# A change to a kernel

A Trainium2 kernel in raw Bass. Each change is traced through the code before it is run; then its result is given, and at the end why.

## The inputs

From the reference program:

~~~python
kernel_name = 'mk_flamingo_gated_d1_seqx_r8_e6acc1'
~~~

The reference program's inputs, by name, type and shape:

~~~text
x: float32 [16, 56, 128]
ctx_1024: float32 [16, 1500, 128]
mask_BxS2_bf1: bool [16, 1500]
g_xattn: float32 [1]
g_ffn: float32 [1]
L0_xattn_ln1_s: float32 [128]
L0_xattn_ln1_b: float32 [128]
L0_xattn_lnc_s: float32 [128]
L0_xattn_lnc_b: float32 [128]
L0_xattn_Wq: float32 [128, 1024]
L0_xattn_Wkv: float32 [128, 2048]
L0_xattn_null_kv: float32 [2, 64]
L0_xattn_Wo: float32 [1024, 128]
L0_xattn_lno_s: float32 [128]
L0_xattn_lno_b: float32 [128]
L0_ffn_wr: float32 [128, 8]
L0_ffn_br: float32 [8]
L0_ffn_w1: float32 [8, 128, 512]
L0_ffn_b1: float32 [8, 512]
L0_ffn_w2: float32 [8, 512, 128]
L0_ffn_b2: float32 [8, 128]
~~~

## The kernel

This version passes the check below. Parts that the changes do not touch are left out, as marked.

~~~python
import concourse.bass as bass
from concourse import mybir
from contextlib import ExitStack
def gated_cross_attention_moe_kernel(nc, x, ctx, mask, cols, rows, Wq, Wkv, Wo, wr, w1, b1, w2, b2,
                                     ident_f32, ident_f16, out):
    fp32, fp16 = mybir.dt.float32, mybir.dt.float16
    ALU = mybir.AluOpType
    ACT = mybir.ActivationFunctionType
    AX = mybir.AxisListType.X
    B, NQ, D = x.shape
    NKEY = ctx.shape[1]
    INNER = Wq.shape[1]
    H = 16
    DH = INNER // H
    NP = H // 2
    E, _, F = w1.shape
    FC = F // 128
    NC = 12
    CK = NKEY // NC
    R = H * NQ
    HR = R // 2
    RT = R // 128
# ... lines 23 to 28 stand in the diff
    GT = NT // 2
# ... lines 30 to 35 stand in the diff
    SHIFT = 10 * 0.6931471805599453
    MASKED = 60000.0
    MASK_BIAS = 1.0e37
# ... lines 39 to 41 left out
    r_dram = nc.dram_tensor("r_scratch", (2, R), fp32, kind="Internal").ap()
    es = ExitStack()
    with es:
        def sb(name, shape, dt=fp32):
            return es.enter_context(nc.sbuf_tensor(name, shape, dt))
        def sem(name):
            return es.enter_context(nc.semaphore(name))
        raw = sb("raw", [CK, 2, NC, D])
        zf = sb("zf", [CK, NC, D])
        z_hi = sb("z_hi", [128, 2, NC, D], fp16)
        z_lo = sb("z_lo", [128, 2, NC, D], fp16)
        zh, zl = z_hi[0:CK], z_lo[0:CK]
        zTh = sb("zTh", [D, 2, NC, 128], fp16)
        zTl = sb("zTl", [D, 2, NC, 128], fp16)
        qh = sb("qh", [D, 2, R], fp16)
# ... lines 57 to 62 left out
        mcol = sb("mcol", [CK, B, NC], fp16)
        mb = sb("mb", [CK, 2, NC])
        Af = sb("Af", [D, R])
        Rb = sb("Rb", [D, R])
# ... lines 67 to 73 left out
        st = sb("st", [CK, NC, 6])
        mu = sb("mu", [CK, NC])
        rs = sb("rs", [CK, NC])
        tmp1 = sb("tmp1", [CK, NC])
# ... lines 78 to 85 stand in the diff
        P07 = sb("P07", [128, 2, RT])
        S7 = sb("S7", [128, RT])
        tot7 = sb("tot7", [128, RT])
        R7 = sb("R7", [128, RT])
# ... lines 90 to 93 left out
        rowbias = sb("rowbias", [D, 1])
# ... lines 95 to 141 left out
        S = es.enter_context(nc.psum_tensor("S", [128, 4, 512], fp32))
        A = es.enter_context(nc.psum_tensor("A", [128, 2, 512], fp32))
        X = es.enter_context(nc.psum_tensor("X", [128, 2, 512], fp32))
# ... lines 145 to 157 left out
        s7_in = sem("s7_in")
        null_in = sem("null_in")
# ... lines 160 to 188 left out
        sim_done = sem("sim_done")
        hi_done = sem("hi_done")
        e_done = sem("e_done")
# ... lines 192 to 206 stand in the diff
        mt_ready = sem("mt_ready")
        slot_done = sem("slot_done")
        stats_done = sem("stats_done")
        zc_done = sem("zc_done")
        mb_done = sem("mb_done")
# ... lines 212 to 217 stand in the diff
        y_done = sem("y_done")
        wsplit = sem("wsplit")
        tanh_done = sem("tanh_done")
# ... lines 221 to 238 left out
        class Chain:
            def __init__(self, s, wait_ge):
                self.sem, self.wait_ge, self.base, self.n = s, wait_ge, 0, 0
            def wait(self):
                self.wait_ge(self.sem, self.base + self.n)
            def link(self, ins):
                ins.then_inc(self.sem, 1)
                self.n += 1
                self.wait()
        def waiter(eng, gate):
            def wait_ge(s, value):
                eng.wait_ge(s, value)
                if not isinstance(value, int):
                    eng.sem_inc(gate, 1)
# ... lines 253 to 256 left out
        EXPERTS_SPLIT = {0: (0, 1), 1: (2, 3), B - 2: (4, 5), B - 1: (6, 7)}
        EXPERTS_LOADED = {0: (2, 3), 1: (4, 5), B - 2: (6, 7)}
        def flags(b):
            return dict(main=b >= 0, prep=b + 1 < B, znext=b + 2 < B, load=b + 3 < B,
# ... lines 261 to 266 stand in the diff
        def iterate(eng, body, last):
            for b in (-1, 0, 1):
                body(b, b % 2, flags(b))
# ... lines 270 to 272 left out
            for b in range(last, B):
# ... lines 274 to 276 left out
        def _(sp):
            sp.dma_start(x_s[:, :, :], x_v).then_inc(ld_x, 16)
            sp.dma_start(Wq_s, Wq).then_inc(ld_wq, 16)
            sp.dma_start(raw[:, 0], ctx_v[0]).then_inc(ld_ctx[0], 16)
            sp.dma_start(Wkv_s[:, 0:INNER], Wkv[:, 0:INNER]).then_inc(ld_wk, 16)
            with nc.allow_non_contiguous_dma("the mask's 12-byte runs"):
                sp.dma_start(mask_s[:, :, :], mask.rearrange("b (p c) -> p b c", c=NC)).then_inc(ld_m, 16)
            sp.dma_start(Wkv_s[:, INNER:2 * INNER], Wkv[:, INNER:2 * INNER]).then_inc(ld_wv, 16)
            sp.dma_start(raw[:, 1], ctx_v[1]).then_inc(ld_ctx[1], 16)
            sp.dma_start(Wo_s[:, :, :], Wo.rearrange("(t p) n -> p t n", p=128)).then_inc(ld_wo, 16)
            sp.dma_start(rows_s[:, :], rows.partition_broadcast(TT)).then_inc(ld_f, 16)
            for dst, src in ((wr_s[:, :], wr), (b1_s[:, :], b1.rearrange("e (f p) -> (e f) p", p=128)),
                             (b2_s[:, :], b2)):
                sp.dma_start(dst, src).then_inc(ld_f, 16)
            def load_expert(e):
                if e >= 2:
                    sp.wait_ge(wsplit, e - 1)
                sp.dma_start(wst[:, e % 2, 0, :], w1[e]).then_inc(ld_we[e % 2], 16)
                sp.dma_start(wst[:, e % 2, 1, :].rearrange("p (f d) -> p f d", d=D),
                             w2[e].rearrange("(f p) d -> p f d", p=128)).then_inc(ld_we[e % 2], 16)
            load_expert(0)
            load_expert(1)
# ... lines 299 to 326 stand in the diff
                    wait_ge(r_out, 16 * b)
                    if f["b_ge2"]:
# ... lines 329 to 334 stand in the diff
                for e in f["wload"]:
                    load_expert(e)
            sp.wait_ge(split1_done, 1)
            turn(0, 0)
            sp.wait_ge(split2_done, 1)
            turn(0, 1)
            move_null(0, 0)
# ... lines 342 to 348 stand in the diff
            sp.wait_ge(r_out, 16 * b)
            sp.wait_ge(an_done, b - 1)
            sp.dma_start(Rb[:, :], r_dram[0:1, :].partition_broadcast(128)).then_inc(rb_in, 16)
            for g in range(NG):
                sp.wait_ge(fin_done, g + 1)
                sp.dma_start(out_v[:, g * GT:(g + 1) * GT, :], xn[:, g * GT:(g + 1) * GT, :]).then_inc(out_done, 16)
            sp.wait_ge(out_done, 16 * NG)
        @block.gpsimd
        def _(pool):
            wait_ge = waiter(pool, pool_gate)
            ch = Chain(pool_step, wait_ge)
            def ln_small(s, m, r, t1, t2, eps, done=None, gain=1.0):
# ... lines 361 to 366 left out
                ch.link(pool.tensor_tensor(t2, s[:, :, 2], s[:, :, 5], ALU.add))
                ch.link(pool.tensor_tensor(t2, t1, t2, ALU.add))
                ch.link(pool.tensor_scalar(t1, t2, gain / D, 0.0, ALU.mult, ALU.add))
                ins = pool.tensor_tensor(r, t1, mhalf[0:m.shape[0], 0:n], ALU.pow)
                ins.then_inc(done, 1) if done else ch.link(ins)
            def wide(v):
                return v.unsqueeze(2).broadcast_to([CK, NC, D])
            def znorm():
                ln_small(st[:, :, :], mu[:, :], rs[:, :], tmp1[:, :], tmp2[:, :], 1e-6)
            def centre(p):
                ins = pool.tensor_tensor(zf[:, :, :], raw[:, p], wide(mu[:, :]), ALU.subtract)
                ins.then_inc(zc_done, 1)
                return ins
# ... lines 380 to 389 stand in the diff
                    wait_ge(hi_done, n + 1)
                else:
                    ch.link(ins)
                pool.tensor_tensor(lo, z, hi, ALU.subtract).then_inc(done, 1)
            def normalise(u):
                ch.link(pool.tensor_tensor(An[:, :, :], Af[:, :].rearrange("d (h n) -> d h n", n=NQ),
# ... lines 396 to 401 stand in the diff
                ch.link(pool.tensor_scalar(w, w, W_SCALE, 0.0, ALU.mult, ALU.add))
# ... lines 403 to 409 stand in the diff
            for e in range(E):
                pool.memset(erow[:, e:e + 1], float(e - E))
            ch.link(pool.memset(rowmask[:, :], 1.0 / W_SCALE))
            ch.link(pool.memset(rowmask[0:1, :], 0.0))
            ch.link(pool.memset(rowbias[:, :], 0.0))
            ch.link(pool.memset(rowbias[0:1, :], -1.0))
# ... lines 416 to 422 left out
            pool.tensor_tensor(rs[:, :], tmp1[:, :], mhalf[0:CK, 0:NC], ALU.pow).then_inc(c0_rs, 1)
            def halves(i, cs):
                pool.wait_ge(xt_copied, i + 1)
                ch.link(pool.tensor_scalar(xTh[:, cs], xT[:, cs], 1.0, 0.0, ALU.mult, ALU.add))
                pool.tensor_tensor(xTl[:, cs], xT[:, cs], xTh[:, cs], ALU.subtract).then_inc(xhl_done, 1)
            halves(0, slice(0, GTOK))
# ... lines 429 to 455 stand in the diff
                if f["tail"]:
                    wait_ge(rb_in, 16 * b)
# ... lines 458 to 468 stand in the diff
            PER = 1 + LN_STEPS + 1 + 2 + 2
            body(-1, 1, flags(-1))
# ... lines 471 to 476 stand in the diff
            with pool.Fori(2, B - 3, 2) as i:
                ch.base, ch.n = PER * i - 2 * PER + n0, 0
                body(i, 0, STEADY[0])
                assert ch.n == PER
                body(i + 1, 1, STEADY[1])
                assert ch.n == 2 * PER
            ch.base, ch.n = 0, n0 + (B - 4) * PER
# ... lines 484 to 489 stand in the diff
            pool.wait_ge(x8_small, 4)
            ts = slice(GT, NT)
            y, x1, xn1 = y_s[:, ts, :], x_s[:, ts, :], xn[:, ts, :]
# ... lines 493 to 497 left out
            ch.link(pool.tensor_tensor(y, y, tiles(mu8[:, 0:GT]), ALU.subtract))
            ch.link(pool.tensor_tensor(y, y, tiles(rs8[:, 0:GT]), ALU.mult))
            ch.link(pool.tensor_tensor(y, y, features(lno_s), ALU.mult))
            ch.link(pool.tensor_tensor(y, y, features(lno_b), ALU.add))
            ch.link(pool.tensor_tensor(y, y, tiles(gates[:, 0:1].broadcast_to([TT, GT])), ALU.mult))
            pool.tensor_tensor(x1, x1, y, ALU.add).then_inc(x1_done, 1)
# ... lines 504 to 506 left out
            pool.tensor_tensor(xn1, xn1, tiles(rs8[:, 0:GT]), ALU.mult).then_inc(xt_in, 1)
            halves(3, slice(GTOK, NTOK))
        @block.scalar
        def _(act):
            act.dma_start(cols_s[:, :], cols).then_inc(ld_cols, 16)
            act.dma_start(idf[:, :], ident_f32).then_inc(ld_idf, 16)
            act.dma_start(idh[:, :], ident_f16).then_inc(ld_idh, 16)
            for s in range(6):
                dst = (WqT, WkT, WvT)[s // 2]
                act.wait_ge(wt_ready, s + 1)
                act.activation(dst[:, 4 * (s % 2):4 * (s % 2) + 4, :].rearrange("p t d -> p (t d)"),
                               X[:, s % 2, :], ACT.Copy,
                               scale=ATT_SCALE * W_SCALE if s < 2 else 1.0).then_inc(wt_copied, 1)
            def xt_copy(i, scale, bias):
                act.wait_ge(xt_ready, i + 1)
                act.activation(xT[:, (i % 2) * GTOK:(i % 2 + 1) * GTOK], (A[:, i] if i < 2 else X[:, 1])[:, 0:GTOK],
                               ACT.Identity, scale=scale, bias=bias).then_inc(xt_copied, 1)
# ... lines 524 to 526 left out
            for s in range(4):
                h0 = 8 * (s // 2) + s % 2
                act.wait_ge(g_ready, s + 1)
                act.activation(Gh[:, h0:h0 + 7:2, :], S[:, s, :].rearrange("p (t d) -> p t d", d=D),
                               ACT.Copy).then_inc(ghi_done, 1)
            def scores_of(c):
                return S[0:CK, 2 * (c % 2):2 * (c % 2) + 2, 0:HR]
            def exps(b, c, p):
                s = scores_of(c)
                act.wait_ge(sim_done, NC * b + c + 1)
                if not (isinstance(b, int) and NC * b + c < PB):
                    act.wait_ge(pv_done, NC * b + c + 1 - PB)
                if c == 0:
                    act.wait_ge(mb_done, b + 1)
                act.activation(s, s, ACT.Exp, bias=mb[:, p, c:c + 1]).then_inc(e_done, 1)
            def exps_hi(b, c):
                act.wait_ge(e_done, NC * b + c + 1)
                act.activation(Ph[:, c % PB, :].rearrange("p (a r) -> p a r", a=2), scores_of(c),
                               ACT.Copy).then_inc(hi_done, 1)
            def value_copy(k):
                h0 = 8 * (k // 2) + k % 2
                act.wait_ge(m_ready, k + 1)
                act.activation(M[:, h0:h0 + 7:2, :], A[:, k % 2, :].rearrange("p (t d) -> p t d", d=D),
                               ACT.Copy, scale=W_SCALE).then_inc(m_copied, 1)
            def queries(n, p, j):
                query_hi(n, p, j, X[:, j, 0:HR])
                if j == 0:
                    act.wait_ge(null_in, 16 * n)
                null_scores(j, X[0:1, j, 0:HR])
            def query_hi(n, p, j, bank):
                act.wait_ge(q_ready, 2 * n + j + 1)
# ... lines 558 to 565 stand in the diff
                    exp_slot = (f["main"] and c + 2 < NC) or (f["prep"] and c + 2 >= NC)
                    shifts_early = c == 9 and f["prep"] and f["main"]
                    queries_early = c >= 10 and f["znext"] and f["main"] and (f["y"] or c == 11)
                    if c == 11 and not f["main"]:
                        queries(b + 2, p, 1)
                    if exp_slot:
                        exps(*ahead(b, c), p if c + 2 < NC else np_)
                    if shifts_early:
                        shifts(nb, np_)
# ... lines 575 to 578 left out
                    if c == 9 and not f["main"]:
                        shifts(nb, np_)
                    if c == 10 and not f["main"]:
                        act.wait_ge(nv_ready, 1)
                        act.activation(NVb[:, :], A[0:TT, 0, 0:D], ACT.Copy).then_inc(m_copied, 1)
                        act.wait_ge(b1_ready, 1)
                        act.activation(b1T[:, :], A[:, 1, 0:E * FC], ACT.Copy).then_inc(b1_copied, 1)
                    if c == 10 and f["znext"] and not queries_early:
# ... lines 587 to 592 stand in the diff
                act.wait_ge(mt_ready, nb + 1)
                act.activation(qh[0:1, np_, :].rearrange("o (r t) -> o r t", t=RT),
                               X[0:1, :, :].rearrange("o a r -> o (a r)")[:, 0:R]
                               .rearrange("o (t r) -> o r t", t=RT), ACT.Copy).then_inc(slot_done, 1)
# ... lines 597 to 602 stand in the diff
            for j in range(2):
                null_scores(j, S[0:1, 2 + j, 0:HR])
            for k in range(1, 4):
# ... lines 606 to 611 left out
            with act.Fori(2, B - 3, 2) as i:
                body(i, 0, STEADY[0])
                body(i + 1, 1, STEADY[1])
            body(B - 2, 0, flags(B - 2))
            body(B - 1, 1, flags(B - 1))
            def hidden(g):
# ... lines 618 to 620 left out
                act.activation(s, s, ACT.Gelu, scale=1.0 / W_SCALE,
                               bias=b1T[:, FC * (n % E) + f:FC * (n % E) + f + 1]).then_inc(gf_done, 1)
# ... lines 623 to 625 left out
                act.activation(gh[:, n % 2, f, :], s, ACT.Copy).then_inc(gh_done, 1)
            def one_hot_copy(g):
                act.wait_ge(ohT_ready, g + 1)
                act.activation(onehT[:, g * GT:(g + 1) * GT, :].rearrange("e t n -> e (t n)"), X[0:E, 1, 0:GTOK],
                               ACT.Copy).then_inc(ohT_copied, 1)
            def bias2_copy(g):
# ... lines 632 to 634 left out
                act.activation(b2s[:, :, :].rearrange("p t d -> p (t d)"), X[0:TT, 1, :],
                               ACT.Copy).then_inc(b2_copied, 1)
# ... lines 637 to 649 left out
        def _(dve):
# ... lines 651 to 672 left out
            def mask_columns():
# ... lines 674 to 677 left out
                dve.tensor_scalar(mcol[:, :, :], maskf[:, :, :], 1.0 - MASKED, MASKED, ALU.mult,
                                  ALU.add).then_inc(mask_ready, 1)
            def g_low(s):
                h0 = 8 * (s // 2) + s % 2
                dve.wait_ge(ghi_done, s + 1)
                dve.tensor_tensor(Gl[:, h0:h0 + 7:2, :], S[:, s, :].rearrange("p (t d) -> p t d", d=D),
                                  Gh[:, h0:h0 + 7:2, :], ALU.subtract).then_inc(glo_done, 1)
            def halves():
                dve.wait_ge(xt_copied, 3)
                ch.link(dve.tensor_copy(xTh[:, 0:GTOK], xT[:, 0:GTOK]))
                dve.tensor_tensor(xTl[:, 0:GTOK], xT[:, 0:GTOK], xTh[:, 0:GTOK], ALU.subtract).then_inc(xhl_done, 1)
# ... lines 689 to 698 left out
            ch.link(dve.tensor_tensor(tmp2[:, :], tmp1[:, :], tmp2[:, :], ALU.add))
            dve.tensor_scalar(tmp1[:, :], tmp2[:, :], 1.0 / D, None, ALU.mult).then_inc(c0_var, 1)
            ch.link(dve.tensor_tensor(mu[:, :], st[:, :, 1], st[:, :, 4], ALU.add))
            ch.link(dve.tensor_scalar(mu[:, :], mu[:, :], 0.5, None, ALU.mult))
            apply_norm(0, xn[:, :, :], x_s[:, :, :], NT, xt_in)
            dve.wait_ge(wt_copied, 4)
            dve.tensor_scalar(WkT[:, :, 0], WkT[:, :, 0], -1.0, nk_c, ALU.mult, ALU.add).then_inc(fold_k, 1)
            dve.tensor_tensor(zf[:, :, :], raw[:, 0], wide12(mu[:, :]), ALU.subtract).then_inc(zc_done, 1)
            mask_columns()
            dve.wait_ge(wt_copied, 6)
            dve.tensor_scalar(WvT[:, :, 0], WvT[:, :, 0], nv_c, None, ALU.subtract).then_inc(fold_v, 1)
            dve.wait_ge(zc_done, 1)
            dve.wait_ge(c0_rs, 1)
# ... lines 712 to 720 stand in the diff
            for i in range(2, 4):
                g_low(i)
            dve.wait_ge(ld_ctx[1], 16)
            stats(st, raw[:, 1], NC, stats_done)
            def residual(step):
                ts = slice(0, GT)
                y = y_s[:, ts, :]
                if step == 0:
                    dve.wait_ge(x8_small, 2)
                    ch.link(dve.tensor_tensor(y, y, wide8(mu8[:, 0:GT], GT), ALU.subtract))
                if step == 1:
                    ch.link(dve.tensor_tensor(y, y, wide8(rs8[:, 0:GT], GT), ALU.mult))
# ... lines 733 to 741 left out
            def tokens():
# ... lines 743 to 745 left out
                dve.tensor_tensor(xn[:, ts, :], xn[:, ts, :], wide8(rs8[:, 0:GT], GT), ALU.mult).then_inc(xt_in, 1)
            def route(g):
# ... lines 748 to 751 left out
                dve.tensor_tensor(scg, X[0:TT, 1, 0:GT * E].rearrange("p (t e) -> p t e", e=E),
                                  br_r.unsqueeze(1).broadcast_to([TT, GT, E]), ALU.add).then_inc(sc_copied, 1)
                dve.wait_ge(sc_copied, g + 1)
                ch.link(dve.reduce_max(scm[:, ts], scg, AX))
                ch.link(dve.tensor_tensor(eq, scg, scm[:, ts].unsqueeze(2).broadcast_to([TT, GT, E]), ALU.is_equal))
                ch.link(dve.tensor_tensor(eq, eq, erow_w, ALU.mult))
                ch.link(dve.tensor_reduce(esel[:, ts], eq, AX, ALU.min))
                ch.link(dve.tensor_tensor(oh, erow_w, esel[:, ts].unsqueeze(2).broadcast_to([TT, GT, E]), ALU.is_equal))
                dve.tensor_scalar(onehs[:, ts, :], oh, 1.0 / W_SCALE, None, ALU.mult).then_inc(oneh_done, 1)
            def sub(b, c):
                k = c % PB
                dve.wait_ge(hi_done, NC * b + c + 1)
# ... lines 764 to 773 stand in the diff
                dst = y_s[:, :, :].rearrange("p t d -> p (t d)")
                lo_ = (b - 2) * (D // 2)
                v = dst[:, lo_:lo_ + D] if isinstance(b, int) else dst[:, bass.ds(lo_, D)]
                dve.scalar_tensor_tensor(v, X[0:TT, bank, 0:D], 1.0 / W_SCALE, NVb[:, :], ALU.mult,
                                         ALU.add).then_inc(y_done, 2)
            def queries(n, p, j, banks=X):
                dve.wait_ge(null_done, 2 * n + j + 1)
                dve.scalar_tensor_tensor(ql[:, p, j * HR:(j + 1) * HR], banks[:, j, 0:HR], rowmask[:, 0:1],
                                         qh[:, p, j * HR:(j + 1) * HR], ALU.mult,
                                         ALU.subtract).then_inc(qlo_done, 1)
            def a_copy(b, b_ge1):
                dve.wait_ge(pv_done, NC * b + NC)
                if b_ge1:
                    dve.wait_ge(an_done, b)
                dve.tensor_copy(Af[:, :].rearrange("d (a r) -> d a r", a=2), A[:, :, 0:HR]).then_inc(a_copied, 1)
            def context_stats(n, p, ks, ld_value):
                if ks[0] == 0:
                    dve.wait_ge(zc_done, n)
                    dve.wait_ge(ld_ctx[p], ld_value)
                for k in ks:
# ... lines 794 to 823 stand in the diff
                    if c == 9 and f["load"]:
                        context_stats(b + 3, 1 - p, range(HC), 16 * ((b - p) // 2 + 2 + p) if isinstance(b, int)
                                      else (b - p) * 8 + 32 + 16 * p)
                    if (f["main"] and c + 2 < NC) or (f["prep"] and c + 2 >= NC):
# ... lines 828 to 837 stand in the diff
                            stats(st8, y_s[:, 0:GT, :], GT, x8_stats)
                        if 2 <= c <= 4:
                            residual(2 * (c - 2))
                            residual(2 * (c - 2) + 1)
                        if c == 7:
                            tokens()
                        if c == 9:
# ... lines 845 to 866 stand in the diff
            def gather(n, t):
                k, e = GT * n + t, n % E
                tile = (n // E) * GT + t
                dve.wait_ge(ye_ready, k + 1)
                if e == 0:
                    dve.tensor_scalar(moe[:, tile, :], YB[k % 3], onehs[:, tile, e:e + 1], None,
                                      ALU.mult).then_inc(ye_done, 1)
                else:
                    dve.wait_ge(ye_done, k - GT + 1)
                    dve.scalar_tensor_tensor(moe[:, tile, :], YB[k % 3], onehs[:, tile, e:e + 1], moe[:, tile, :],
                                             ALU.mult, ALU.add).then_inc(ye_done, 1)
            def low(g):
                n, f = divmod(g, FC)
                dve.wait_ge(gh_done, g + 1)
                dve.tensor_tensor(gl[n % 2][:, f, :], S[:, g % 4, 0:GTOK], gh[:, n % 2, f, :],
                                  ALU.subtract).then_inc(gl_done, 1)
            def finish(g):
                ts = slice(g * GT, (g + 1) * GT)
                dve.wait_ge(ye_done, GT * E * (g + 1))
                dve.wait_ge(b2_copied, g + 1)
                dve.tensor_tensor(moe[:, ts, :], moe[:, ts, :], b2s[:, :, :], ALU.add).then_inc(moe_fin, 1)
                dve.wait_ge(moe_fin, g + 1)
                dve.scalar_tensor_tensor(xn[:, ts, :], moe[:, ts, :], gates[:, 1:2], x_s[:, ts, :], ALU.mult,
                                         ALU.add).then_inc(fin_done, 1)
            for g in range(NG * E * FC):
                if g == 2:
                    a_copy(B - 1, True)
                low(g)
# ... lines 895 to 901 stand in the diff
                    stats(st8, y_s[:, GT:NT, :], GT, x8_stats)
                if g == X1_DVE:
# ... lines 904 to 913 left out
        def _(pe):
            mm = pe.matmul
# ... lines 916 to 952 left out
            def value_step(k):
                if k < 16:
                    s, i = divmod(k, 4)
                    if i == 0:
                        pe.wait_ge(*((xt_copied, s + 1) if s < 2 else (m_copied, s - 1)))
                    ins = head_product(s, i, WvT, Wo_s, A[:, s % 2, :])
                    if i == 3:
                        ins.then_inc(m_ready, 1)
                elif k < 16 + NP:
                    t = k - 16
                    if t == 0:
                        pe.wait_ge(m_copied, 3)
                    ins = mm(A[0:TT, 0, 0:D], nvrep[:, :], Wo_s[:, t, :], start=(t == 0), stop=(t == NP - 1))
                    if t == NP - 1:
                        ins.then_inc(nv_ready, 1)
                else:
# ... lines 969 to 981 stand in the diff
                    for a in range(2):
                        ins = mm(S[:, 2 * (c % 2) + a, 0:HR], z[:, p, c, :], q[:, p, a * HR:(a + 1) * HR],
                                 start=(n == 0), stop=(n == 2))
                ins.then_inc(sim_done, 1)
            def pv(b, c, p, b_ge1, half):
                if c == 0 and half == 0:
                    if b_ge1:
                        pe.wait_ge(a_copied, b)
# ... lines 990 to 1003 left out
                if half == 1:
                    ins.then_inc(pv_done, 1)
            def queries(n, p, j, n_ge1, banks=X):
                if n_ge1 and j == 0:
                    pe.wait_ge(slot_done, n)
                xh, xl = (v[:, n * NQ:(n + 1) * NQ] if isinstance(n, int) else v[:, bass.ds(n * NQ, NQ)]
                          for v in (xTh, xTl))
                for i in range(H // 2):
                    h = j * (H // 2) + i
                    o = banks[:, j, i * NQ:(i + 1) * NQ]
                    mm(o, Gh[:, h, :], xh, start=True, stop=False)
                    mm(o, Gh[:, h, :], xl, start=False, stop=False)
                    ins = mm(o, Gl[:, h, :], xh, start=False, stop=True)
# ... lines 1017 to 1042 stand in the diff
                if c == 8 and part == 2:
                    pe.wait_ge(mneg_done, nb + 1)
                    for t in range(RT):
                        ins = mm(X[0:1, t // 4, (t % 4) * 128:(t % 4 + 1) * 128], mneg[:, t:t + 1], idh[:, :],
                                 start=True, stop=True)
                    ins.then_inc(mt_ready, 1)
                    if not f["main"]:
                        for k in range(16, 17 + NP):
                            value_step(k)
                if c == 10 and part >= 1 and f["znext"]:
                    queries(b + 2, p, part - 1, True)
            def project(b, bank):
                pe.wait_ge(an_done, b)
# ... lines 1056 to 1062 left out
            def body(b, p, f):
                for c in range(NC):
# ... lines 1065 to 1087 left out
                    if c == NC - 1 and f["y"]:
                        if f["znext"]:
                            pe.wait_ge(qlo_done, 2 * b + 5)
# ... lines 1091 to 1111 left out
            def up(g):
                n, f = divmod(g, FC)
                e = n % E
                if g < 4:
                    pe.wait_ge(lo_done, NC * B - 1 + g // 2)
# ... lines 1117 to 1127 left out
            def down(n, t):
                k, e, p = GT * n + t, n % E, n % 2
                if k == 0:
                    pe.wait_ge(a_copied, B)
# ... lines 1132 to 1147 left out
            pe.wait_ge(split1_done, 1)
# ... lines 1149 to 1158 left out
            for k in range(NG * E * GT):
# ... lines 1160 to 1167 left out
                if k == XT_PE:
                    pe.wait_ge(y_done, B)
# ... lines 1170 to 1204 left out
~~~

## The check

Each version is built for the chip and then run in the instruction-level simulator with its race detector on. The run must end, and the outputs must be finite and agree with the reference within bounds. A version can fail by a data race, a semaphore race, a deadlock, NaN or inf, wrong values, a read of memory that it has not written, or a refusal by the build. The simulator fills memory that was never written with NaN and refuses most reads of bytes that still belong to an earlier tile.

## Change 1, to the kernel above

~~~diff
--- before.py
+++ after.py
@@ -23,6 +23,7 @@
     KC = NC // 3
     KB = KC * CK
     NMX = 3 * RT
+    NPR = (NMX + 1) // 2
     TT = 2 * NQ
     NT = B // 2
     NTOK = B * NQ
@@ -30,6 +31,7 @@
     NG = 2
     GTOK = GT * TT
     HC = NC // 2
+    ZC = 8
     PB = 4
     ATT_SCALE = float(H) ** -0.5
     W_SCALE = 64.0
@@ -78,8 +80,7 @@
         tmp2 = sb("tmp2", [CK, NC])
         mhalf = sb("mhalf", [128, NC])
         nullrow = sb("nullrow", [1, R])
-        null7 = sb("null7", [128, 2, RT])
-        mx4 = sb("mx4", [128, RT, 4])
+        mx4 = sb("mx4", [128, 2, 4, RT])
         shift0 = sb("shift0", [128, 1])
         mneg = sb("mneg", [128, RT], fp16)
         t7 = sb("t7", [128, RT])
@@ -192,15 +193,14 @@
         lo_done = sem("lo_done")
         pv_done = sem("pv_done")
         a_copied = sem("a_copied")
-        zth_in = [sem("zth_in_first"), sem("zth_in_second")]
-        ztl_in = [sem("ztl_in_first"), sem("ztl_in_second")]
+        zth_in = [[sem(f"zth_in_{h_}_{u_}") for h_ in ("first", "second")] for u_ in ("even", "odd")]
+        ztl_in = [[sem(f"ztl_in_{h_}_{u_}") for h_ in ("first", "second")] for u_ in ("even", "odd")]
         q_ready = sem("q_ready")
         qhi_done = sem("qhi_done")
         qlo_done = sem("qlo_done")
         null_done = sem("null_done")
         mx_ready = sem("mx_ready")
         mx_red = sem("mx_red")
-        ns_done = sem("ns_done")
         mneg_done = sem("mneg_done")
         t7_done = sem("t7_done")
         p0_done = sem("p0_done")
@@ -212,6 +212,7 @@
         split1_done = sem("split1_done")
         split2h_done = sem("split2h_done")
         split2_done = sem("split2_done")
+        tot_done = sem("tot_done")
         r_done = sem("r_done")
         an_done = sem("an_done")
         y_ready = sem("y_ready")
@@ -261,6 +262,11 @@
                         tail=b >= 1, b_ge2=b >= 2, y=b >= 2 and b % 2 == 0, t0y=b >= 3 and b % 2 == 1,
                         prev=b >= 0, wexp=EXPERTS_SPLIT.get(b, ()), wload=EXPERTS_LOADED.get(b, ()),
                         group=b == B - 1)
+        PAIRS = {0: (0,), 1: (1,), 2: (2,), 3: (3, 4), 4: (5,), 5: (6, 7), 6: (8,), 7: (9, 10)}
+        def pair(i):
+            return range(2 * i, min(2 * i + 2, NMX))
+        def pair_banks(b, i):
+            return S[:, 0:2] if isinstance(b, int) and b < 0 and i % 2 else X
         STEADY = [flags(4), flags(5)]
         for f_ in STEADY:
             f_["load"] = True
@@ -299,28 +305,25 @@
             wait_ge = waiter(sp, sp_gate)
             def move_null(n, p):
                 wait_ge(null_done, 2 * n + 2)
-                sp.dma_start(null7[:, p, :], nullrow[0:1, :].rearrange("o (r t) -> o r t", t=RT)).then_inc(null_in, 16)
+                sp.dma_start(mx4[:, p, 3, :], nullrow[0:1, :].rearrange("o (r t) -> o r t", t=RT)).then_inc(null_in, 16)
             def turn(p, half):
-                cs = slice(half * HC, (half + 1) * HC)
+                cs = slice(0, ZC) if half == 0 else slice(ZC, NC)
                 for z, zT, landed in ((z_hi, zTh, zth_in), (z_lo, zTl, ztl_in)):
                     sp.dma_start_transpose(zT[:, p, cs, :],
-                                           z[:, p, cs, :].rearrange("p c d -> p (c d)")).then_inc(landed[half], 16)
+                                           z[:, p, cs, :].rearrange("p c d -> p (c d)")).then_inc(landed[p][half], 16)
             def body(b, p, f):
-                if f["prep"] and f["main"]:
-                    wait_ge(sim_done, NC * b)
-                    wait_ge(split1_done, b + 2)
-                    turn(1 - p, 0)
-                    wait_ge(split2_done, b + 2)
-                    turn(1 - p, 1)
+                if f["tail"]:
+                    wait_ge(a_copied, b)
+                    if f["b_ge2"]:
+                        wait_ge(tot_done, b - 1)
+                    sp.dma_start(S7[:, :], Af[0:1, :].rearrange("o (r t) -> o r t", t=RT)).then_inc(s7_in, 16)
                 if f["load"]:
                     wait_ge(zc_done, b + 2)
                     wait_ge(stats_done, b + 2)
                     sp.dma_start(raw[:, 1 - p], ctx_v[b + 3]).then_inc(ld_ctx[1 - p], 16)
-                if f["tail"]:
-                    wait_ge(a_copied, b)
-                    if f["b_ge2"]:
-                        wait_ge(r_done, b - 1)
-                    sp.dma_start(S7[:, :], Af[0:1, :].rearrange("o (r t) -> o r t", t=RT)).then_inc(s7_in, 16)
+                if f["prep"] and f["main"]:
+                    wait_ge(split2_done, b + 2)
+                    turn(1 - p, 1)
                 if f["tail"]:
                     wait_ge(r_done, b)
                     sp.dma_start(r_dram[0, :].rearrange("(r t) -> r t", t=RT), R7[:, :]).then_inc(r_out, 16)
@@ -329,6 +332,10 @@
                         wait_ge(an_done, b - 1)
                     sp.dma_start(Rb[:, :], r_dram[0:1, :].partition_broadcast(128)).then_inc(rb_in, 16)
                 if f["znext"]:
+                    if f["main"]:
+                        wait_ge(sim_done, NC * b + NC)
+                    wait_ge(split1_done, b + 3)
+                    turn(p, 0)
                     if f["main"]:
                         wait_ge(t7_done, b + 1)
                     move_null(b + 2, p)
@@ -342,7 +349,7 @@
             iterate(sp, body, B - 4)
             b = B
             sp.wait_ge(a_copied, b)
-            sp.wait_ge(r_done, b - 1)
+            sp.wait_ge(tot_done, b - 1)
             sp.dma_start(S7[:, :], Af[0:1, :].rearrange("o (r t) -> o r t", t=RT)).then_inc(s7_in, 16)
             sp.wait_ge(r_done, b)
             sp.dma_start(r_dram[0, :].rearrange("(r t) -> r t", t=RT), R7[:, :]).then_inc(r_out, 16)
@@ -380,10 +387,11 @@
             def scale():
                 ch.link(pool.tensor_tensor(zf[:, :, :], zf[:, :, :], wide(rs[:, :]), ALU.mult))
             def split(n, p, c0, done, hi_done=None):
-                cols = mcol[:, n, c0:c0 + HC] if isinstance(n, int) else \
-                    mcol[:, :, :].rearrange("p b c -> p (b c)")[:, bass.ds(n * NC + c0, HC)]
-                ch.link(pool.tensor_copy(zh[:, p, c0:c0 + HC, 0], cols))
-                hi, lo, z = zh[:, p, c0:c0 + HC, 1:D], zl[:, p, c0:c0 + HC, 1:D], zf[:, c0:c0 + HC, 1:D]
+                c1 = NC if c0 else ZC
+                cols = mcol[:, n, c0:c1] if isinstance(n, int) else \
+                    mcol[:, :, :].rearrange("p b c -> p (b c)")[:, bass.ds(n * NC + c0, c1 - c0)]
+                ch.link(pool.tensor_copy(zh[:, p, c0:c1, 0], cols))
+                hi, lo, z = zh[:, p, c0:c1, 1:D], zl[:, p, c0:c1, 1:D], zf[:, c0:c1, 1:D]
                 ins = pool.tensor_scalar(hi, z, 1.0, 0.0, ALU.mult, ALU.add)
                 if hi_done:
                     ins.then_inc(hi_done, 1)
@@ -396,6 +404,17 @@
                                            Rb[:, :].rearrange("d (h n) -> d h n", n=NQ), ALU.mult))
                 ch.link(pool.tensor_scalar(Anh[:, :, u, :], An[:, :, :], 1.0, 0.0, ALU.mult, ALU.add))
                 pool.tensor_tensor(Anl[:, :, u, :], An[:, :, :], Anh[:, :, u, :], ALU.subtract).then_inc(an_done, 1)
+            def total(n, p):
+                wait_ge(s7_in, 16 * (n + 1))
+                wait_ge(p0_done, n + 1)
+                if not (isinstance(n, int) and n < 1):
+                    wait_ge(r_done, n)
+                pool.tensor_tensor(tot7[:, :], S7[:, :], P07[:, p, :], ALU.add).then_inc(tot_done, 1)
+            def null_exponent(n, p):
+                wait_ge(mneg_done, n + 1)
+                if not (isinstance(n, int) and n < 1):
+                    wait_ge(p0_done, n)
+                pool.tensor_tensor(t7[:, :], mneg[:, :], mx4[:, p, 3, :], ALU.add).then_inc(t7_done, 1)
             def split_expert(e):
                 w = wst[:, e % 2]
                 pool.wait_ge(ld_we[e % 2], 32 * (e // 2 + 1))
@@ -403,7 +422,7 @@
                 ch.link(pool.tensor_scalar(wh[:, e], w, 1.0, 0.0, ALU.mult, ALU.add))
                 pool.tensor_tensor(wl[:, e], w, wh[:, e], ALU.subtract).then_inc(wsplit, 1)
             ch.link(pool.memset(mhalf[:, :], -0.5))
-            ch.link(pool.memset(shift0[:, :], SHIFT - 1.0))
+            ch.link(pool.memset(shift0[:, :], SHIFT))
             ch.link(pool.memset(z_hi[96:128], 0.0))
             ch.link(pool.memset(z_lo[96:128], 0.0))
             pool.memset(zl[:, :, :, 0:1], 0.0)
@@ -429,27 +448,27 @@
             halves(1, slice(GTOK, NTOK))
             pool.wait_ge(mask_ready, 1)
             pool.wait_ge(z0_done, 1)
-            split(0, 0, HC, split2_done, split2h_done)
+            split(0, 0, ZC, split2_done, split2h_done)
             pool.tensor_copy(mb[:, 0, :], mbias[:, 0, :]).then_inc(mb_done, 1)
             def body(b, p, f):
                 if f["prep"] and f["main"]:
                     if f["tail"]:
                         wait_ge(pv_done, NC * b)
                         wait_ge(e_done, NC * b)
-                    split(b + 1, 1 - p, HC, split2_done, split2h_done)
+                    split(b + 1, 1 - p, ZC, split2_done, split2h_done)
                     rows = mbias[:, b + 1, :] if isinstance(b, int) else \
                         mbias[:, :, :].rearrange("p b c -> p (b c)")[:, bass.ds((b + 1) * NC, NC)]
                     pool.tensor_copy(mb[:, 1 - p, :], rows).then_inc(mb_done, 1)
                 if f["znext"]:
                     wait_ge(stats_done, b + 3)
                     znorm()
+                if f["tail"]:
+                    total(b - 1, 1 - p)
+                if f["znext"]:
                     wait_ge(split2_done, b + 2)
                     centre(p)
                     wait_ge(zc_done, b + 3)
                     scale()
-                    if f["main"]:
-                        wait_ge(pv_done, NC * b + HC)
-                    split(b + 2, p, 0, split1_done)
                 if f["group"]:
                     ln_tiles(1, 1e-6, GT)
                     ln_tiles(2, 1e-5, GT)
@@ -458,11 +477,12 @@
                     if f["b_ge2"] and p == 1:
                         wait_ge(y_ready, b - 1)
                     normalise(1 - p)
-                if f["prep"]:
-                    wait_ge(mneg_done, b + 2)
-                    if f["prev"]:
-                        wait_ge(p0_done, b + 1)
-                    pool.tensor_tensor(t7[:, :], mneg[:, :], null7[:, 1 - p, :], ALU.subtract).then_inc(t7_done, 1)
+                if f["prep"] and f["main"]:
+                    null_exponent(b + 1, 1 - p)
+                if f["znext"]:
+                    if f["main"]:
+                        wait_ge(pv_done, NC * b + ZC)
+                    split(b + 2, p, 0, split1_done)
                 for e in f["wexp"]:
                     split_expert(e)
             LN_STEPS = 9
@@ -471,6 +491,7 @@
             pool.wait_ge(m_copied, 4)
             ch.link(pool.tensor_scalar(Mh[:, :, :], M[:, :, :], 1.0, 0.0, ALU.mult, ALU.add))
             pool.tensor_tensor(Ml[:, :, :], M[:, :, :], Mh[:, :, :], ALU.subtract).then_inc(m_split, 1)
+            null_exponent(0, 0)
             for b in (0, 1):
                 body(b, b % 2, flags(b))
             n0 = ch.n
@@ -484,6 +505,7 @@
             for b in (B - 2, B - 1):
                 body(b, b % 2, flags(b))
             b = B
+            total(b - 1, 1)
             wait_ge(rb_in, 16 * b)
             normalise(1)
             ln_tiles(3, 1e-6, GT)
@@ -558,8 +580,8 @@
                 act.activation(qh[:, p, j * HR:(j + 1) * HR], bank, ACT.Identity,
                                scale=rowmask[:, 0:1], bias=rowbias[:, 0:1]).then_inc(qhi_done, 1)
             def null_scores(j, row):
-                act.activation(nullrow[0:1, j * HR:(j + 1) * HR], row, ACT.Copy,
-                               scale=-1.0 / W_SCALE).then_inc(null_done, 1)
+                act.activation(nullrow[0:1, j * HR:(j + 1) * HR], row, ACT.Identity,
+                               scale=1.0 / W_SCALE, bias=rowbias[0:1, 0:1]).then_inc(null_done, 1)
             def body(b, p, f):
                 nb, np_ = b + 1, 1 - p
                 for c in range(NC):
@@ -587,6 +609,8 @@
                         queries(b + 2, p, 0)
                     if c == 2 and f["main"]:
                         null_weight(b, p)
+                    if c == NC - 1 and f["main"] and f["prep"]:
+                        a_copy(b, f["tail"])
                     if f["group"] and c == 9:
                         xt_copy(2, 1.0, 0.0)
             def shifts(nb, np_):
@@ -597,6 +621,12 @@
             def null_weight(b, p):
                 act.wait_ge(t7_done, b + 1)
                 act.activation(P07[:, p, :], t7[:, :], ACT.Exp, bias=shift0[:, 0:1]).then_inc(p0_done, 1)
+            def a_copy(b, b_ge1):
+                act.wait_ge(pv_done, NC * b + NC)
+                if b_ge1:
+                    act.wait_ge(an_done, b)
+                act.activation(Af[:, :].rearrange("d (a r) -> d a r", a=2), A[:, :, 0:HR],
+                               ACT.Copy).then_inc(a_copied, 1)
             value_copy(0)
             for j in range(2):
                 query_hi(0, 0, j, S[:, 2 + j, 0:HR])
@@ -712,9 +742,9 @@
             dve.tensor_tensor(zf[:, :, :], zf[:, :, :], wide12(rs[:, :]), ALU.mult).then_inc(z0_done, 1)
             dve.wait_ge(z0_done, 1)
             dve.wait_ge(mask_ready, 1)
-            ch.link(dve.tensor_copy(zh[:, 0, 0:HC, 0], mcol[:, 0, 0:HC]))
-            ch.link(dve.tensor_copy(zh[:, 0, 0:HC, 1:D], zf[:, 0:HC, 1:D]))
-            dve.tensor_tensor(zl[:, 0, 0:HC, 1:D], zf[:, 0:HC, 1:D], zh[:, 0, 0:HC, 1:D],
+            ch.link(dve.tensor_copy(zh[:, 0, 0:ZC, 0], mcol[:, 0, 0:ZC]))
+            ch.link(dve.tensor_copy(zh[:, 0, 0:ZC, 1:D], zf[:, 0:ZC, 1:D]))
+            dve.tensor_tensor(zl[:, 0, 0:ZC, 1:D], zf[:, 0:ZC, 1:D], zh[:, 0, 0:ZC, 1:D],
                               ALU.subtract).then_inc(split1_done, 1)
             for i in range(2):
                 g_low(i)
@@ -764,10 +794,8 @@
                 dve.tensor_tensor(Pl[:, k, :].rearrange("p (a r) -> p a r", a=2),
                                   S[0:CK, 2 * (c % 2):2 * (c % 2) + 2, 0:HR],
                                   Ph[:, k, :].rearrange("p (a r) -> p a r", a=2), ALU.subtract).then_inc(lo_done, 1)
-            def reciprocals(b, p):
-                dve.wait_ge(s7_in, 16 * (b + 1))
-                dve.wait_ge(p0_done, b + 1)
-                ch.link(dve.tensor_tensor(tot7[:, :], S7[:, :], P07[:, p, :], ALU.add))
+            def reciprocals(b):
+                dve.wait_ge(tot_done, b + 1)
                 dve.reciprocal(R7[:, :], tot7[:, :]).then_inc(r_done, 1)
             def take_y(b, bank):
                 dve.wait_ge(y_ready, b)
@@ -794,30 +822,24 @@
                     ins = dve.bn_stats(st[:, k, :], raw[:, p, k, :])
                 if ks[-1] == NC - 1:
                     ins.then_inc(stats_done, 1)
-            def reduce(nb, j):
-                blk, t = divmod(j, RT)
-                dve.wait_ge(mx_ready, NMX * nb + j + 1)
-                dve.reduce_max(mx4[:, t, blk:blk + 1], X[:, j % 2, 0:KB], AX).then_inc(mx_red, 1)
+            def reduce(b, nb, np_, i):
+                js = pair(i)
+                dve.wait_ge(mx_ready, NPR * nb + i + 1)
+                dve.reduce_max(mx4[:, np_].rearrange("q k t -> q (k t)")[:, js[0]:js[0] + len(js)],
+                               pair_banks(b, i)[:, 0:len(js), 0:KB], AX).then_inc(mx_red, 1)
             def body(b, p, f):
                 nb, np_ = b + 1, 1 - p
                 for c in range(NC):
-                    j0 = 3 * (c - 1)
-                    maxima = f["prep"] and 1 <= c <= 7
-                    if maxima and c == 3:
+                    if f["prep"]:
+                        for i in PAIRS.get(c, ()):
+                            reduce(b, nb, np_, i)
+                    if c == 8 and f["prep"]:
+                        dve.wait_ge(mx_red, NPR * (nb + 1))
                         dve.wait_ge(null_in, 16 * (nb + 1))
-                        dve.tensor_scalar(mx4[:, :, 3], null7[:, np_, :], -1.0, -1.0, ALU.mult, ALU.add).then_inc(ns_done, 1)
-                    if maxima:
-                        reduce(nb, j0)
-                        reduce(nb, j0 + 1)
-                    if maxima and c == 7:
-                        reduce(nb, j0 + 2)
-                        dve.wait_ge(mx_red, NMX * (nb + 1))
-                        dve.wait_ge(ns_done, nb + 1)
                         if f["prev"]:
                             dve.wait_ge(t7_done, nb)
-                        dve.tensor_reduce(mneg[:, :], mx4[:, :, :], AX, ALU.max, negate=True).then_inc(mneg_done, 1)
-                    if c == NC - 1 and f["main"] and f["prep"]:
-                        a_copy(b, f["tail"])
+                        dve.tensor_reduce(mneg[:, :], mx4[:, np_].rearrange("q k t -> q t k"), AX, ALU.max,
+                                          negate=True).then_inc(mneg_done, 1)
                     late = c == 10 and not f["y"]
                     if c >= 10 and f["znext"] and not late:
                         queries(b + 2, p, c - 10)
@@ -828,10 +850,9 @@
                         sub(*ahead(b, c))
                     if f["znext"] and late:
                         queries(b + 2, p, c - 10)
-                    if maxima and c < 7:
-                        reduce(nb, j0 + 2)
-                    if c == 0 and f["main"] and f["znext"]:
-                        context_stats(b + 2, p, range(HC, NC), None)
+                    if c < 2 and f["main"]:
+                        if f["znext"]:
+                            context_stats(b + 2, p, range(HC + 3 * c, HC + 3 * c + 3), None)
                     if f["group"]:
                         if c == 0:
                             dve.wait_ge(y_done, NT)
@@ -845,22 +866,19 @@
                             halves()
                         if c == 11:
                             route(0)
-                    if c == 5 and f["tail"]:
-                        reciprocals(b - 1, 1 - p)
+                    if c == 4 and f["tail"]:
+                        reciprocals(b - 1)
                     if c == NC - 1 and f["y"]:
                         take_y(b, 0)
             queries(0, 0, 0, S[:, 2:4, :])
             queries(0, 0, 1, S[:, 2:4, :])
             for b in (-1, 0, 1):
                 body(b, b % 2, flags(b))
-            n0, PER = ch.n, 1
+            n0 = ch.n
             with dve.Fori(2, B - 5, 2) as i:
-                ch.base, ch.n = PER * i - 2 * PER + n0, 0
                 body(i, 0, STEADY[0])
-                assert ch.n == PER
                 body(i + 1, 1, STEADY[1])
-                assert ch.n == 2 * PER
-            ch.base, ch.n = 0, n0 + (B - 6) * PER
+                assert ch.n == n0
             for b in range(B - 4, B):
                 body(b, b % 2, flags(b))
             YB = [A[0:TT, 0, 0:D], A[0:TT, 1, 0:D], X[0:TT, 0, 0:D]]
@@ -895,7 +913,7 @@
                 if g >= FC:
                     gather((g - FC) // GT, g % GT)
                 if g == 4:
-                    reciprocals(B - 1, 1)
+                    reciprocals(B - 1)
                 if g == Y_DVE:
                     take_y(B, 1)
                     dve.wait_ge(y_done, B)
@@ -969,13 +987,15 @@
                     pe.wait_ge(ld_f, 16 * 4)
                     pe.wait_ge(m_copied, 4)
                     pe.transpose(A[:, 1, 0:E * FC], b1_s[:, :], idf[0:E * FC, 0:E * FC]).then_inc(b1_ready, 1)
+            def turned(n, p):
+                return 16 * ((n - p) // 2 + 1) if isinstance(n, int) else (n - p) * 8 + 16
             def sim(b, c, p):
                 if c == 0:
                     pe.wait_ge(slot_done, b + 1)
                     pe.wait_ge(qlo_done, 2 * b + 2)
                     for half in range(2):
-                        pe.wait_ge(zth_in[half], 16 * b + 16)
-                        pe.wait_ge(ztl_in[half], 16 * b + 16)
+                        pe.wait_ge(zth_in[p][half], turned(b, p))
+                        pe.wait_ge(ztl_in[p][half], turned(b, p))
                 if not (isinstance(b, int) and NC * b + c < 2):
                     pe.wait_ge(lo_done, NC * b + c - 1)
                 for n, (z, q) in enumerate(((zTh, qh), (zTh, ql), (zTl, qh))):
@@ -1017,26 +1037,29 @@
                 ins.then_inc(q_ready, 1)
             def aux(b, p, c, part, f):
                 nb, np_ = b + 1, 1 - p
-                if 1 <= c <= 7:
-                    j = 3 * (c - 1) + part
-                    blk, t = divmod(j, RT)
-                    if j < 2:
-                        if j == 0:
-                            pe.wait_ge(zth_in[0], 16 * nb + 16)
-                            if f["t0y"]:
-                                pe.wait_ge(y_done, b - 1)
+                if part % 2 == 0 and part // 2 < len(PAIRS.get(c, ())):
+                    i = PAIRS[c][part // 2]
+                    if i == 0:
+                        pe.wait_ge(zth_in[np_][0], turned(nb, np_))
+                        if f["t0y"]:
+                            pe.wait_ge(y_done, b - 1)
                         if f["main"]:
-                            pe.wait_ge(qlo_done, 2 * nb + 1 + j)
+                            pe.wait_ge(qlo_done, 2 * nb + 2)
                         else:
                             pe.wait_ge(qhi_done, 2)
-                    else:
-                        pe.wait_ge(mx_red, NMX * nb + j - 1)
-                    if j == RT:
-                        pe.wait_ge(zth_in[1], 16 * nb + 16)
-                    mm(X[:, j % 2, 0:KB].rearrange("p (c k) -> p c k", k=CK), qh[:, np_, t:R:RT],
-                       zTh[:, np_, blk * KC:(blk + 1) * KC, 0:CK], start=True, stop=True).then_inc(mx_ready, 1)
-                    if not f["main"] and j % 2:
-                        value_step(4 + j // 2)
+                    elif f["main"]:
+                        pe.wait_ge(mx_red, NPR * nb + i)
+                    elif i > 1:
+                        pe.wait_ge(mx_red, i - 1)
+                    if i == RT:
+                        pe.wait_ge(zth_in[np_][1], turned(nb, np_))
+                    for j in pair(i):
+                        blk, t = divmod(j, RT)
+                        ins = mm(pair_banks(b, i)[:, j % 2, 0:KB].rearrange("p (c k) -> p c k", k=CK),
+                                 qh[:, np_, t:R:RT], zTh[:, np_, blk * KC:(blk + 1) * KC, 0:CK], start=True, stop=True)
+                    ins.then_inc(mx_ready, 1)
+                    if not f["main"] and i < NPR - 1:
+                        value_step(4 + i)
                 if c == 8 and not f["main"] and part == 1:
                     value_step(14)
                     value_step(15)
~~~

### Trace

**1. Hunks in order.**
- NPR is the pair count over NMX = 3·RT. ZC = 8 is the first-part chunk count.
- null7 goes. mx4 becomes [128, 2, 4, RT], with the null score at k = 3.
- zth_in and ztl_in become [parity][half]. ns_done goes and tot_done comes.
- PAIRS, pair and pair_banks: X, or S banks 0-1 on odd pairs at b = -1.
- SP: S7 DMA first, then load, turn second, R7 out, Rb, turn first for b+2, null move.
- Pool: split widths; total (tot7) and null_exponent (t7) moved or added; shift0 changed; first split moved later; null_exponent(0, 0) and total(B-1, 1) added.
- ACT: null_scores uses Identity with rowbias. a_copy (Af from A) at c = 11.
- DVE: ZC in prologue; reciprocals loses the sum; paired reduce; mneg at c = 8; stats split over c = 0, 1; reciprocals at c = 4; Chain period removed.
- PE: turned(), paired matmuls in aux.

**2. Pair indices.** The literal names (null7) and the pair table suggest RT = 7, NMX = 21, NPR = 11. PAIRS lists 0..10, each once and ascending. Pair 0 is j = 0, 1; pair 6 is j = 12, 13 (blk 1); pair 7 is j = 14, 15 (blk 2, chunks 8..11); pair 10 is j = 20 alone. mx4's "(k t)" column is blk·7 + t = j, so columns match. `if i == RT` waits for the second part exactly at pair 7, and ZC = 8 covers blk 0 and 1. Aux parts 0 and 2 select one or two pairs per chunk. The calls of aux, at c = 0 too, are in left-out lines.

**3. Are pair banks reused too early?** In main bodies pair i waits `mx_red, NPR * nb + i`, so pair i-1 has been reduced. Pair 0 waits qlo_done 2nb+2: the DVE low queries have read both X banks, and null_done came before them. After an even body's project into X bank 0, pair 0 at c = 0 waits `y_done, b - 1`; at b = 3 that is 2, which take_y(2, 0) supplies.
At b = -1, pair i > 1 waits mx_red i-1, meaning pair i-2 is finished: the user of the same banks. Pair 1 writes S banks 0-1 with no wait of its own. Earlier users are ghi copies and g_low reads. qhi_done 2, waited at pair 0, follows query matmuls that read all of Gl, hence all four g_low; the explicit glo wait is left out. sim(0, 0) writes S 0-1 only after slot_done 1, which follows mneg and all 11 reductions.

**4. Can DVE and PE lock each other at c = 3?** DVE now reduces pairs 3 and 4 before sub(b, 5). PE's part 2 issues pair 4 after some sim and pv work. pv(b, 3) needs sub(b, 3), done at DVE c = 1; sim(b, 5) waits lo_done 12b+4, which is sub(b, 3) as well. Nothing in PE's c = 3 needs sub(b, 5). No cycle. Value steps: i = 0..9 gives 4..13, then 14, 15 as before.

**5. Transposes.** turn(1-p, 1) lost its wait on sim_done 12b. At b = 1 the previous SP body's first-part turn waited sim_done 12·0+12 = 12, which is 12b; SP issues in order. At b = 0 slot 1 is fresh. turn(p, 0) for b+2 waits sim_done 12b+12, so sims of b have read zTh and zTl. Counts: n = 0 and 1 wait 16, n = 2 and 3 wait 32; the dynamic form at n = 3, p = 1 is 2·8+16 = 32. Each semaphore gets its next 16 only after PE met the previous count, so no in-flight sharing. All transposes come from SP, one stream, as the Trainium skill's DMA page asks.

**6. z_hi and z_lo overwrites.** The first split waits `pv_done, NC * b + ZC`, covering pv chunks 0..7; the second waits 12b for the previous slot user. Their transposes completed before sim. Widths: c0 = 0 gives 8, c0 = 8 gives 4; the prologue writes 0:8 on DVE and 8:12 on Pool. zf is recentred only after split2_done b+2, and the first split sits earlier on Pool with linked steps between.

**7. Null score.** Old: null7 = -s, mx4 row = s-1, t7 = mneg+s, bias SHIFT-1. New: stored s-1 (rowbias[0] = -1), t7 = mneg+s-1, bias SHIFT. Equal. Identity takes the [1,1] bias; rowbias is already an operand of the preceding query_hi. The DMA to mx4[:, p, 3] for n = b+2 waits t7_done b+1; that follows mneg_done b+1, so both old readers are done. Pool reads it after mneg_done, which DVE raises after null_in. The reads match the write.

**8. total.** `s7_in`, `p0_done` and `r_done, n` guard S7, P07 and tot7. S7's refill waits tot_done b-1. Is P07[:, p] overwritten while total(b-2) reads? null_weight(b) waits t7_done b+1, issued after normalise in Pool body b-1, which waited rb_in 16(b-1), hence R7, r_done and tot_done b-1. Completed, not merely issued. R7: SP waited r_out 16b before the next S7, which precedes the next total and reciprocal. Ordered.

**9. a_copy on ACT.** ACT waits pv_done 12b+12 and an_done b. an_done b follows rb_in, s7_in, so the DMA read of Af is over too. pv(b+1, 0) waits a_copied b+1. PE's pv(b, 11) needs subs through 11 and hi from c = 9, nothing ACT issues after the copy. The last a_copy stays on DVE after an_done B-1, which follows a_copied B-1, so the two incrementing engines are ordered. Removing DVE's pv wait: Pl reuse still follows hi_done, whose exps waited pv_done for c-4.

**10. Cycle over one body b.** SP: S7 (a_copied b from body b-1), load, turn second (split2, Pool's start), then r_done b. DVE reciprocals at c = 4 need tot_done b; Pool reaches total after stats_done b+3, raised at DVE c = 1. normalise follows, then null_exponent (mneg at c = 8), first split, SP turn, and PE needs it only in body b+1 c = 0. ACT null_weight at c = 2 needs t7 from the previous Pool body. mneg at c = 8 waits null_in from SP body b-1. At start, null_exponent(0, 0) waits mneg_done 1 after m_copied 4; both come from body -1 work that does not need Pool afterwards. At the end total(B-1, 1) waits r_done B-1 (c = 4 of the last body) and s7_in 16B; P07 slot is 1 since B is even. The waits unwind.

**11. Chains and build.** Pool links per body: 1+9+1+2+2, unchanged, since neither total nor null_exponent links. DVE's removed link was the only one in the period; `assert ch.n == n0` checks it and base stays 0. mx4 growth is tens of bytes, semaphores grow by four. Reduction over [128, 2, KB] of PSUM has one PSUM input; legal. The stats ranges 6..8 and 9..11 raise stats_done once.

**12. Weighing.** No fault was found. The riskiest new access is PE's write of S banks 0-1 at pair 1 of body -1, closed by PE's explicit glo wait ahead of the query matmuls that read Gl; the next is the P07 overwrite, closed by rb_in. The remaining doubt lies in left-out PE lines around aux at c = 0. The forecast is a pass.

Verdict before the run: it passes the check (chance of passing: 83 in 100).

### Result

The version passed the check. It also gave the right result on a Trainium2 chip.

## Why change 1 passed

A near version failed with a semaphore race:

~~~text
SemaphoreRace: SP (I-80) increments semaphore 152:zth_in_first from 16 to 32 and is not ordered after PE (I-3178)'s wait for it >= 16, which can be met by SP (I-69) (incremented it to 16) and also by this update: on hardware the wait may pass after either.
~~~

From that version to this one:

~~~diff
--- before.py
+++ after.py
@@ -194,6 +194,6 @@
         pv_done = sem("pv_done")
         a_copied = sem("a_copied")
-        zth_in = [sem("zth_in_first"), sem("zth_in_second")]
-        ztl_in = [sem("ztl_in_first"), sem("ztl_in_second")]
+        zth_in = [[sem(f"zth_in_{h_}_{u_}") for h_ in ("first", "second")] for u_ in ("even", "odd")]
+        ztl_in = [[sem(f"ztl_in_{h_}_{u_}") for h_ in ("first", "second")] for u_ in ("even", "odd")]
         q_ready = sem("q_ready")
         qhi_done = sem("qhi_done")
@@ -311,5 +311,5 @@
                 for z, zT, landed in ((z_hi, zTh, zth_in), (z_lo, zTl, ztl_in)):
                     sp.dma_start_transpose(zT[:, p, cs, :],
-                                           z[:, p, cs, :].rearrange("p c d -> p (c d)")).then_inc(landed[half], 16)
+                                           z[:, p, cs, :].rearrange("p c d -> p (c d)")).then_inc(landed[p][half], 16)
             def body(b, p, f):
                 if f["tail"]:
@@ -988,4 +988,6 @@
                     pe.wait_ge(m_copied, 4)
                     pe.transpose(A[:, 1, 0:E * FC], b1_s[:, :], idf[0:E * FC, 0:E * FC]).then_inc(b1_ready, 1)
+            def turned(n, p):
+                return 16 * ((n - p) // 2 + 1) if isinstance(n, int) else (n - p) * 8 + 16
             def sim(b, c, p):
                 if c == 0:
@@ -993,6 +995,6 @@
                     pe.wait_ge(qlo_done, 2 * b + 2)
                     for half in range(2):
-                        pe.wait_ge(zth_in[half], 16 * b + 16)
-                        pe.wait_ge(ztl_in[half], 16 * b + 16)
+                        pe.wait_ge(zth_in[p][half], turned(b, p))
+                        pe.wait_ge(ztl_in[p][half], turned(b, p))
                 if not (isinstance(b, int) and NC * b + c < 2):
                     pe.wait_ge(lo_done, NC * b + c - 1)
@@ -1039,5 +1041,5 @@
                     i = PAIRS[c][part // 2]
                     if i == 0:
-                        pe.wait_ge(zth_in[0], 16 * nb + 16)
+                        pe.wait_ge(zth_in[np_][0], turned(nb, np_))
                         if f["t0y"]:
                             pe.wait_ge(y_done, b - 1)
@@ -1051,5 +1053,5 @@
                         pe.wait_ge(mx_red, i - 1)
                     if i == RT:
-                        pe.wait_ge(zth_in[1], 16 * nb + 16)
+                        pe.wait_ge(zth_in[np_][1], turned(nb, np_))
                     for j in pair(i):
                         blk, t = divmod(j, RT)
~~~

The easiest thing to break was the completion count of the first-part transposes. SP now issues the first part for item b+2 in body b, a body earlier than before, so two such transposes can be outstanding before PE has waited for the older one.

The near version kept one semaphore for both. In body -1, `turn(p, 0)` for item 1 has no `sim_done` wait, because `f["main"]` is false. Its increment from 16 to 32 (I-80) was therefore unordered with PE's wait for 16 (I-3178), which either DMA's increments can meet. That wait is likely the one at pair 0 or in `sim`; the message names only the instruction.

Here `landed[p][half]` gives items 0 and 1 separate semaphores. The next first-part user of the same one is item b+2, issued behind `wait_ge(sim_done, NC * b + NC)`. By then PE has passed its waits for item b. From b = 1 on, the second half of item b+1 follows that wait from the previous SP body, which is sim_done 12b; at b = 0 it is the first user of its semaphore. `turned` gives 16, 16, 32, 32 for items 0 to 3.

The rule is in the message. The Trainium skill's DMA page also warns that two DMAs in flight on one semaphore can fill each other's count, because up to 16 engines finish independently.

The trace in hindsight. The forecast was right. Step 5 decided it: the counts per parity recount as written, and "Each semaphore gets its next 16 only after PE met the previous count" is the property the near version lacked. That step proves it by the `sim_done` waits it quotes. Step 12 ranks the write of S banks 0-1 as the riskiest access, while the near version failed at the transpose semaphores. Steps 2 and 4 depend on PE's order of aux calls in left-out lines, and step 3 on the left-out wait for the low half of G. The pass settles for this build that pair 1 of body -1 and aux at c = 0 are ordered well enough, and the chip gave the right result too.

To carry over. When a DMA is issued a turn earlier, check that no earlier wait on its completion semaphore can still be pending at its increment. If one can, and the increment is not ordered after the increments which that wait counts either, order it after them or give each outstanding slot its own semaphore, with wait counts recomputed per slot.
